# Two-layer LSTM with attention between layers and a feed-forward block

A Trainium2 kernel in raw Bass, and a series of changes to it. Each change is traced through the code, then its result is given.

Each engine runs its own block, and explicit semaphores order every access across engines. The tensor engine adds bias, input projections and recurrent products into PSUM gate banks, with the output-gate columns of both chunks of a pass in `bankV`; ScalarE applies the gate functions, and VectorE runs the cell scan and writes the new state to `ring`, `h_hi` and `h_lo`. Time runs in passes of `STEPS` (16) steps, two chunks of `CH` (8) steps each, with the first and sometimes the last pass unrolled around a `Fori` loop. Attention products, projections for the next chunk and the feed-forward block are placed between the recurrent steps. In `bankV` the output-gate bias is seeded, from the third chunk on, by a ScalarE copy (`seed_o`), and `add_zeros` keeps the tensor engine busy there without changing the sums.

## The inputs

The reference program's inputs, by name, type and shape:

~~~text
x: float32 [16, 128, 128]
cond_1024: float32 [16, 128]
L0_cond_Wx: float32 [128, 512]
L0_cond_Wh: float32 [128, 512]
L0_cond_b: float32 [512]
L0_attn_W_theta: float32 [32, 128]
L0_attn_W_phi: float32 [32, 128]
L0_attn_W_g: float32 [128, 128]
L0_cond2_Wx: float32 [128, 512]
L0_cond2_Wh: float32 [128, 512]
L0_cond2_b: float32 [512]
L0_ffn_W1: float32 [128, 512]
L0_ffn_b1: float32 [512]
L0_ffn_W2: float32 [512, 128]
L0_ffn_b2: float32 [128]
~~~

## The kernel

This version passes the check below. Parts that the changes do not touch are left out, as marked.

~~~python
import math
from contextlib import ExitStack
import concourse.bass as bass
from concourse import mybir
def build(nc, x, cond, l1_wx, l1_wh, l1_b, w_theta, w_phi, w_g,
          l2_wx, l2_wh, l2_b, f_w1, f_b1, f_w2, f_b2, out):
    f32 = mybir.dt.float32
    bf16 = mybir.dt.bfloat16
    f16 = mybir.dt.float16
    ALU = mybir.AluOpType
    ACT = mybir.ActivationFunctionType
    NB, T, D = x.shape
    H = D
    LAT = w_theta.shape[0]
    P = 128
    CH = P // NB
    NCH = T // CH
    ITER = NCH // 2
    STEPS = 2 * CH
    NJ = f_w1.shape[1] // P
    WARM1 = [0, 0, 0, 0, 1, 3, 1, 3]
    WARM2 = [0, 2, 1, 2, 2, 2, 2, 3]
    GI, GF, GO, GG = range(4)
    GATES = [GF, GG, GI, GO]
    GINNER = [GG, GI]
    SC_OUT = 1.0 / math.sqrt(D)
    Z_UNIT = 2.0 ** 10
    W_LOW, W_HIGH = 2.0 ** 8, 2.0 ** 18
    i32 = mybir.dt.int32
    EXPONENT = 0x7F800000
    ctx = ExitStack()
    with ctx:
        def sb(name, shape, dt=f32):
            return ctx.enter_context(nc.sbuf_tensor(name, shape, dt))
        def ps(name):
            return ctx.enter_context(nc.psum_tensor(name, [P, 512], f32))
        def sem(name):
            return ctx.enter_context(nc.semaphore(name))
# ... lines 39 to 128 left out
        gi_ready = [sem("gi_ready1"), sem("gi_ready2")]
        o_ready = [sem("o_ready1"), sem("o_ready2")]
        f_done = [sem("f_done1"), sem("f_done2")]
        scan_inputs = [sem("scan_inputs1"), sem("scan_inputs2")]
        h_inputs = [sem("h_inputs1"), sem("h_inputs2")]
        scale_made = [sem("scale_made1"), sem("scale_made2")]
        top_ready = [sem("top_ready1"), sem("top_ready2")]
        wh2_loaded = sem("wh2_loaded")
        units_set = sem("units_set")
        ring_cleared = sem("ring_cleared")
        o_done = [sem("o_done1"), sem("o_done2")]
        c_ready = [sem("c_ready1"), sem("c_ready2")]
        h_ready = [sem("h_ready1"), sem("h_ready2")]
        hi_ready = [sem("hi_ready1"), sem("hi_ready2")]
        lo_ready = [sem("lo_ready1"), sem("lo_ready2")]
        parts_ready = [sem("parts_ready1"), sem("parts_ready2")]
        hist_done = sem("hist_done")
        o_bias_ready = sem("o_bias_ready")
        o_bias_kept = sem("o_bias_kept")
        o_seeded = sem("o_seeded")
        rows_ready = sem("rows_ready")
        rows_cleared = sem("rows_cleared")
        rows_moved = [sem("rows_moved0"), sem("rows_moved1")]
        outer_ready = sem("outer_ready")
        p_kept = sem("p_kept")
        late_attn_ready = sem("late_attn_ready")
        batch_ready = sem("batch_ready")
        queries_ready = sem("queries_ready")
        queries_kept = sem("queries_kept")
        scores_ready = sem("scores_ready")
        scores_kept = sem("scores_kept")
        rows0_ready = sem("rows0_ready")
        rows0_kept = sem("rows0_kept")
        early_attn_ready = sem("early_attn_ready")
        x2_first = sem("x2_first")
        x2_done = sem("x2_done")
        xin_loaded = [sem("xin_loaded0"), sem("xin_loaded1")]
# ... lines 166 to 174 left out
        def gate_cols(g):
            return slice(g * H, (g + 1) * H)
        x_ctb = x.rearrange("b (c t) d -> c t b d", t=CH)
        out_tb = out.rearrange("b (c t) d -> c t b d", t=CH)
        def h_unit(layer):
            return scale[layer][:, 0:1]
        def w_unit(layer):
            return scale[layer][:, 1:2]
        def h_back(layer):
            return scale[layer][:, 2:3]
        def pair_back(layer):
            return scale[layer][:, 3:4]
        def part(layer, which, g):
            return wh_parts[layer][:, which, gate_cols(g)]
        def rest_of_first(g):
            nc.vector.scalar_tensor_tensor(out=part(0, 1, g), in0=wh[0][:, gate_cols(g)], scalar=w_unit(0),
                                           in1=part(0, 0, g), op0=ALU.mult, op1=ALU.subtract
                                           ).then_inc(parts_ready[0], 1)
        PARTS = [2 + 3, 3 + 2]
        SCALED = 10
        SET2 = 1 + 2 + 1 + 1 + 1
        def at(eng, value):
            return value if isinstance(value, int) else eng.snap(value)
        @block.sync
        def _(sp):
# ... lines 200 to 206 left out
            def move_rows(c, slot):
                sp.wait_ge(rows_kept, c + 3 + (c == NCH - 1))
                sp.dma_start(rows_t[c * CH:(c + 1) * CH, :, :], rows[:, slot, :]).then_inc(rows_moved[slot], 16)
            for c in range(NCH):
                if c < NCH - 1:
# ... lines 212 to 218 left out
            for slot in range(2):
                sp.sem_inc(xres_loaded[slot], 16)
                sp.sem_inc(xin_loaded[slot], 16)
            sp.wait_ge(x2_done, NB // 2)
            def bring(i, half):
                c = i * 2 + half
                sp.wait_ge(y_ready, c)
                sp.dma_start(xres[:, half:half + 1, :], x2T[:, bass.ds(c, 1), :]).then_inc(xres_loaded[half], 16)
                sp.wait_ge(x2_projected, c)
                sp.dma_start(xin[:, 1 - half:2 - half, :], x2T[:, bass.ds(c + 1, 1), :]
                             ).then_inc(xin_loaded[1 - half], 16)
            def store(c, slot, count):
                sp.wait_ge(y_copied, count + 1)
                sp.dma_start(out_tb[c], y_sb[:, slot, :]).then_inc(y_stored[slot], 16)
            sp.dma_start(xres[:, 1, :], x2T[:, 1, :]).then_inc(xres_loaded[1], 16)
            store(0, 0, 2)
            with sp.Fori(1, ITER) as i:
                bring(i, 0)
                c1 = sp.snap(i * 2 - 1)
                sp.wait_ge(y_copied, c1 + 3)
                sp.dma_start(out_tb[bass.ds(c1, 1)].rearrange("o t b d -> (o t) b d"), y_sb[:, 1, :]
                             ).then_inc(y_stored[1], 16)
                bring(i, 1)
                c2 = sp.snap(i * 2)
                sp.wait_ge(y_copied, c2 + 3)
                sp.dma_start(out_tb[bass.ds(c2, 1)].rearrange("o t b d -> (o t) b d"), y_sb[:, 0, :]
                             ).then_inc(y_stored[0], 16)
# ... lines 246 to 249 left out
        def _(pool):
# ... lines 251 to 268 left out
            pool.dma_start(b2[:], f_b2.unsqueeze(0).broadcast_to([P, D])).then_inc(weights2_loaded, 16)
            nc.gpsimd.memset(x2T[:, NCH, :], 0.0).then_inc(set2_ready, 1)
            nc.gpsimd.memset(rows[:, 0, :], 0.0).then_inc(rows_cleared, 1)
        UP_BANKS = [bankU, cell, gibank[0], fbank[0]]
        @block.tensor
        def _(pe):
            def gate_out(p, g):
                if g == GF:
                    return fbank[p][:, 0:P]
                if g == GO:
                    return bankV[:, (2 + p) * P:(3 + p) * P]
                return gibank[p][:, 0:2 * P].rearrange("p (t g b) -> p t g b", g=2, b=NB)[:, :, GINNER.index(g), :]
            def step_out(p, t, g):
                if g in (GF, GO):
                    return gate_out(p, g)[:, NB * t:NB * t + NB]
                c0 = (2 * t + GINNER.index(g)) * NB
                return gibank[p][:, c0:c0 + NB]
            def moving(tile, g):
                return tile if g in (GF, GO) else tile.rearrange("p (t b) -> p t b", b=NB)
            def bias_gate(layer, p, g):
                return nc.tensor.matmul(gate_out(p, g), bias[layer][:, gate_cols(g)],
                                        moving(ones[:, :], g),
                                        start=g in (GF, GG), stop=False, skip_group_check=True)
            def project_gate(layer, p, g, tile):
                return nc.tensor.matmul(gate_out(p, g), wx[layer][:, gate_cols(g)], moving(tile, g),
                                        start=False, stop=False, skip_group_check=True)
            def keep_warm(bank, n):
                for _ in range(n):
                    nc.tensor.matmul(bank[:, :], warm_w[:], warm_x[:], start=True, stop=True)
            def initial(layer, g):
                return nc.tensor.matmul(step_out(0, 0, g), wh[layer][:, gate_cols(g)], h0[:], start=False,
                                        stop=True, skip_group_check=True)
            def add_zeros(n, layer, count):
                pe.wait_ge(o_done[layer], count)
                for _ in range(n):
                    nc.tensor.matmul(bankV[:, :], zeros[:, 0:P], warm_x[:], start=False, stop=True,
                                     skip_group_check=True)
            def top_product(layer, out, made=2):
                pe.wait_ge(scale_made[layer], made)
                nc.tensor.matmul(out, ones[:], w_diag[:], start=True, stop=True).then_inc(top_ready[layer], 1)
            def step(layer, s, count, o_parts=None, seeded=None):
                p, t = s // CH, s % CH
                def passes(h, gs):
                    for g in gs:
                        for part in range(2):
                            last = nc.tensor.matmul(step_out(p, t, g), wh_parts[layer][:, part, gate_cols(g)],
                                                    h[:, (s - 1) % STEPS, :],
                                                    start=False, stop=True, skip_group_check=True)
                    return last
                pe.wait_ge(h_ready[layer], count)
                nc.tensor.matmul(step_out(p, t, GF), whf[layer][:], ring[:, (s - 1) % STEPS, :],
                                 start=False, stop=True, skip_group_check=True).then_inc(f_ready[layer], 1)
                pe.wait_ge(hi_ready[layer], count)
                passes(h_hi, [GG, GI])
                pe.wait_ge(lo_ready[layer], count)
                passes(h_lo, [GG, GI]).then_inc(gi_ready[layer], 1)
                if o_parts:
                    pe.wait_ge(parts_ready[layer], o_parts)
                if seeded is not None:
                    pe.wait_ge(o_seeded, seeded)
                passes(h_hi, [GO])
                passes(h_lo, [GO]).then_inc(o_ready[layer], 1)
            first_two = hist[:, 0:2, :].rearrange("p c n -> p (c n)")
            pe.wait_ge(consts_ready, 1)
# ... lines 333 to 336 left out
            pe.wait_ge(cond_loaded, 16)
            nc.tensor.transpose(bankY[:, 0:NB], cond_rows[:], ident[0:NB, 0:NB]).then_inc(cond_transposed, 1)
            pe.wait_ge(bias_ready, 1)
            bias_gate(0, 0, GG)
# ... lines 341 to 350 left out
            pe.wait_ge(wx_ready, 1)
            project_gate(0, 0, GG, xT[:, 0, :]).then_inc(gi_ready[0], 1)
            pe.wait_ge(consts_ready, 2)
            nc.tensor.matmul(bankV[:, :], zeros[:, 0:P], warm_x[:], start=True, stop=True, skip_group_check=True)
            bias_gate(0, 0, GO)
            initial(0, GO)
            project_gate(0, 0, GO, xT[:, 0, :]).then_inc(o_ready[0], 1)
            bias_gate(0, 0, GF)
            project_gate(0, 0, GF, xT[:, 0, :]).then_inc(f_ready[0], 1)
            pe.wait_ge(attn_w_loaded, 48)
            nc.tensor.matmul(bankY[:, 0:P], wtp[:, 1, :], wtp[:, 0, :], start=True, stop=True)
# ... lines 362 to 367 left out
            def row_products(half, bank):
                nc.tensor.matmul(bank[:, 0:2 * D], ring[:, CH * half:CH * half + CH, :].rearrange("p t b -> p (t b)"),
                                 proj[:].rearrange("p a n -> p (a n)"), start=True, stop=True).then_inc(rows_ready, 1)
            def score_products(c0, keys, q0, n):
                return nc.tensor.matmul(bankY[:, 2 * P + c0:2 * P + c0 + n], keys, queries[:, q0:q0 + n],
                                        start=True, stop=True)
            def early_attention(values, c0, q0, n):
                return nc.tensor.matmul(bankV[:, q0:q0 + n], values, scores[:, c0:c0 + n],
                                        start=False, stop=True, skip_group_check=True)
            def rhs(i, p):
                return xT[:, bass.ds(i * 2 + (p + 1), 1), :].rearrange("p c n -> p (c n)")
            def beside1(i, s, first=False, last=False):
                p, t = s // CH, s % CH
                if t == 0:
                    pe.wait_ge(rows_loaded[1 - p], i * 16 + 16 * (p + 1))
                    nc.tensor.transpose(bankU[:, 0:P], x_rows[:, 1 - p, :], ident[:]).then_inc(x_transposed, 1)
                if s == 2 and first:
                    pe.wait_ge(rows_kept, 1)
                    pe.sem_inc(rows_ready, 1)
                if t == 0 and not (first and s == 0):
                    pe.wait_ge(rows_kept, i * 2 + (p + 1))
                    row_products(1 - p, bankY)
                if t in (0, 1):
                    for g in (GATES[0:1], GATES[1:3])[t]:
                        bias_gate(int(last), 1 - p, g)
                if s == 1 and first:
                    pe.wait_ge(o_done[0], 2)
                    bias_gate(0, 1, GO).then_inc(o_bias_ready, 1)
                if t == 2:
                    pe.wait_ge(xT_kept, i * 2 + (p + 2))
                    nc.tensor.matmul(bankU[:, 0:2 * P], proj_at[:], first_two, start=True, stop=True
                                     ).then_inc(queries_ready, 1)
                if t == 4:
                    pe.wait_ge(queries_kept, i * 2 + (p + 1))
                    pe.wait_ge(rows_kept, i * 2 + (p + 2))
                    score_products(0, ring[:, CH * (1 - p):CH * (2 - p), :].rearrange("p t b -> p (t b)"), 0, 2 * P
                                   ).then_inc(scores_ready, 1)
                if t == 2 and not last:
                    project_gate(0, 1 - p, GF, rhs(i, p))
                if t == 3:
                    for g in GATES[1:]:
                        if g == GO:
                            pe.wait_ge(o_seeded, i * 2 + (p + 1))
                            pe.wait_ge(o_done[0], i * STEPS + (s + 1))
                        if last:
                            initial(1, g)
                        else:
                            project_gate(0, 1 - p, g, rhs(i, p))
                if s == 5 and first:
                    pe.wait_ge(scale_made[1], 5)
                keep_warm(bankU, WARM1[t])
                if t == 6:
                    pe.wait_ge(scores_kept, i * 2 + (p + 1))
                    pe.wait_ge(o_done[0], i * STEPS + (s + 1))
                    early_attention(rows[:, p, D:2 * D], 0, 0, 2 * P)
                elif t not in (0, 1, 3):
                    add_zeros(1, 0, i * STEPS + (s + 1))
            for s in range(STEPS):
                if s == 1:
                    pe.wait_ge(parts_ready[0], 4)
                if s > 0:
                    step(0, s, s, o_parts=PARTS[0] if s == 1 else None, seeded={2: 1, CH + 1: 2}.get(s))
                if s == 8:
                    pe.wait_ge(o_bias_kept, 1)
                beside1(0, s, first=True)
                if s == 4:
                    top_product(1, bankU[:, 2 * P:3 * P], 4)
                if s == 7:
                    pe.wait_ge(weights2_loaded, 96)
                    nc.tensor.matmul(bankU[:, 0:P], bias[1][:, gate_cols(GO)], ones[:], start=True, stop=True
                                     ).then_inc(o_bias_ready, 1)
            with pe.Fori(1, ITER - 1) as i:
                for s in range(STEPS):
                    step(0, s, i * STEPS + s, seeded=i * 2 + (s // CH + 1) if s % CH == 1 else None)
                    beside1(i, s)
            for s in range(STEPS):
                if s == CH:
                    pe.wait_ge(set2_ready, SET2)
                step(0, s, (ITER - 1) * STEPS + s, seeded=NCH - 1 + s // CH if s % CH == 1 else None)
                beside1(ITER - 1, s, last=s >= CH)
            last_keys = ring[:, CH:STEPS, :].rearrange("p t b -> p (t b)")
            pe.wait_ge(h_ready[0], T)
# ... lines 450 to 453 left out
            for g in GINNER:
                bias_gate(1, 1, g)
            pe.wait_ge(scores_kept, NCH + 1)
            pe.wait_ge(rows_kept, NCH + 2)
            early_attention(rows[:, 0, D:2 * D], 0, 0, P).then_inc(early_attn_ready, 1)
            pe.wait_ge(rows_kept, NCH + 3)
            bias_gate(1, 1, GF)
            pe.wait_ge(x2_first, 1)
            project_gate(1, 0, GG, x2T[:, 0, :])
            project_gate(1, 0, GI, x2T[:, 0, :]).then_inc(gi_ready[1], 1)
            project_gate(1, 0, GO, x2T[:, 0, :]).then_inc(o_ready[1], 1)
            project_gate(1, 0, GF, x2T[:, 0, :]).then_inc(f_ready[1], 1)
            pe.sem_inc(x2_projected, 1)
            pe.wait_ge(parts_ready[1], PARTS[1])
            def outer_pair(q):
                if q >= 1:
                    pe.wait_ge(p_kept, q)
                for k in range(2):
                    last = nc.tensor.matmul(bankU[:, P * k:P * k + P],
                                            rows_t[:, 2 * q + k, 0:D], rows_t[:, 2 * q + k, D:2 * D],
                                            start=True, stop=True)
                last.then_inc(outer_ready, 1)
            LATE = T - STEPS
            def attend_pair(q):
                pe.wait_ge(p_kept, q + 1)
                if q >= 1:
                    pe.wait_ge(x2_done, q)
                for k in range(2):
                    last = nc.tensor.matmul(bankY[:, LATE * k:LATE * k + LATE],
                                            p_batch[:, 2 * q + k, :],
                                            hist_late[:, 2 * q + k, :], start=True, stop=True)
                last.then_inc(late_attn_ready, 1)
            def ffn_up(half, j, bank=bankU):
                return nc.tensor.matmul(bank[:, P * j:P * j + P],
                                        w1[:, j * P:j * P + P],
                                        ring[:, CH * half:CH * half + CH, :].rearrange("p t b -> p (t b)"),
                                        start=True, stop=True)
            def ffn_down(j):
                return nc.tensor.matmul(bankY[:, 0:D], relu[:, j, :], w2[:, j, :], start=False, stop=(j == NJ - 1))
            def residual(x2):
                return nc.tensor.matmul(bankY[:, 0:D], x2, ident[:], start=True, stop=False)
            for s in range(STEPS):
                if s == 2:
                    pe.wait_ge(x2_first, 2)
                if s > 0:
                    step(1, s, s, seeded={4: NCH + 1, 12: NCH + 2}.get(s))
                if s == 0:
                    nc.tensor.matmul(bankU[:, 0:D], hist[:, 0, :], proj[:, 1, :], start=True, stop=True
                                     ).then_inc(rows0_ready, 1)
                    score_products(0, last_keys, P, P)
                    score_products(P, hist[:, 0, :], P, P).then_inc(scores_ready, 1)
                if s == 1:
                    pe.wait_ge(rows0_kept, 1)
                    pe.wait_ge(scores_kept, NCH + 2)
                    keep_warm(bankY, 2)
                    pe.wait_ge(o_done[1], 2)
                    early_attention(rows[:, 0, D:2 * D], 0, P, P)
                    early_attention(rows0[:], P, P, P).then_inc(early_attn_ready, 1)
                if s == 2:
                    pe.wait_ge(rows_moved[1], 16 * (ITER + 1))
                    pe.wait_ge(rows_moved[0], 16 * (ITER + 2))
                if 2 <= s < 2 + NB // 2:
                    outer_pair(s - 2)
                if s in (2, 3):
                    for g in (GATES[0:1], GATES[1:3])[s - 2]:
                        project_gate(1, 1, g, x2T[:, 1, :])
                if 4 <= s < 4 + NB // 2:
                    attend_pair(s - 4)
                if s == 4:
                    pe.wait_ge(o_seeded, NCH + 1)
                    pe.wait_ge(o_done[1], 5)
                    project_gate(1, 1, GO, x2T[:, 1, :]).then_inc(x2_projected, 1)
                if s in (8, 9, 12):
                    bias_gate(1, 0, {8: GF, 9: GG, 12: GI}[s])
                if s in (10, 11):
                    if s == 10:
                        pe.wait_ge(p_kept, NB // 2)
                    for j in (2 * s - 20, 2 * s - 19):
                        last = ffn_up(0, j)
                    if s == 11:
                        last.then_inc(hidden_ready, 2)
                if s == 12:
                    pe.wait_ge(x2_done, NB // 2)
                    project_gate(1, 0, GF, x2T[:, 2, :])
                    project_gate(1, 0, GG, x2T[:, 2, :])
                if s == 13:
                    project_gate(1, 0, GI, x2T[:, 2, :])
                    pe.wait_ge(o_seeded, NCH + 2)
                    pe.wait_ge(o_done[1], 14)
                    project_gate(1, 0, GO, x2T[:, 2, :]).then_inc(x2_projected, 1)
                if s == 14:
                    residual(x2T[:, 0, :])
                    pe.wait_ge(relu_done, 4 + 2)
                    ffn_down(0)
                    ffn_down(1)
                if s == 15:
                    pe.wait_ge(relu_done, 4 + 4)
                    ffn_down(2)
                    ffn_down(3).then_inc(y_ready, 2)
                if s in (2, 13, 14, 15):
                    add_zeros(1, 1, s + 1)
            with pe.Fori(1, ITER) as i:
                for s in range(STEPS):
                    p, t = s // CH, s % CH
                    step(1, s, i * STEPS + s, seeded=i * 2 + (p + NCH + 1) if t == 1 else None)
                    c = i * 2 + p
                    if t == 0:
                        pe.wait_ge(y_copied, c + 1)
                        keep_warm(bankY, 2)
                        for j in range(2):
                            ffn_up(1 - p, j)
                    if t == 1:
                        for j in range(2, 4):
                            last = ffn_up(1 - p, j)
                        last.then_inc(hidden_ready, 1)
                    if t == 2:
                        pe.wait_ge(xres_loaded[1 - p], i * 16 + 16)
                        pe.wait_ge(y_copied, c + 1)
                        residual(xres[:, 1 - p, :])
                    if t == 4:
                        pe.wait_ge(relu_done, c * 4 + 2)
                        ffn_down(0)
                        ffn_down(1)
                    if t == 5:
                        pe.wait_ge(relu_done, c * 4 + 4)
                        ffn_down(2)
                        ffn_down(3).then_inc(y_ready, 1)
                    if t == 2:
                        pe.wait_ge(xin_loaded[1 - p], i * 16 + 16)
                    if t in (2, 3, 6):
                        g = {2: GF, 3: GG, 6: GI}[t]
                        bias_gate(1, 1 - p, g)
                        project_gate(1, 1 - p, g, xin[:, 1 - p, :])
                    if t == 7:
                        pe.wait_ge(o_seeded, c + (NCH + 1))
                        pe.wait_ge(o_done[1], i * STEPS + (s + 1))
                        project_gate(1, 1 - p, GO, xin[:, 1 - p, :]).then_inc(x2_projected, 1)
                    if WARM2[t]:
                        add_zeros(WARM2[t], 1, i * STEPS + (s + 1))
            pe.wait_ge(xres_loaded[1], 16 * (ITER + 1))
            pe.wait_ge(y_copied, NCH + 1)
            residual(xres[:, 1, :])
            pe.wait_ge(hi_ready[1], T)
            for j in range(NJ):
                ffn_up(1, j, UP_BANKS[j]).then_inc(hidden_ready, 1)
            for j in range(NJ):
                if j % 2 == 0:
                    pe.wait_ge(relu_done, 4 * NCH + 1 + j // 2)
                else:
                    pe.wait_ge(relu_act_done, 1 + j // 2)
                last = ffn_down(j)
            last.then_inc(y_ready, 1)
        @block.scalar
        def _(act):
            act.dma_start(wh[0][:], l1_wh).then_inc(wh1_loaded, 16)
            act.dma_start(wx[0][:], l1_wx).then_inc(wx1_loaded, 16)
            act.wait_ge(ident_ready, 2)
            nc.scalar.activation(warm[:], ident[:, 0:1], ACT.Sigmoid)
            act.wait_ge(x_transposed, 1)
            nc.scalar.mul(xT[:, 0, :], bankU[:, 0:P], Z_UNIT).then_inc(xT_kept, 1)
            act.wait_ge(cond_transposed, 1)
            nc.scalar.mul(h0[:], bankY[:, 0:NB], Z_UNIT).then_inc(h0_kept, 1)
            def high_parts(layer):
                nc.scalar.mul(wh_parts[layer][:, 0, :], wh[layer][:], w_unit(layer)).then_inc(parts_ready[layer], 1)
            def keep_proj(k):
                if k == 0:
                    act.wait_ge(proj_ready, 1)
                    act.wait_ge(scale_made[0], SCALED)
                    nc.scalar.mul(proj[:, 0, :], bankY[:, 0:P], pair_back(0))
                    nc.scalar.mul(proj[:, 1, :], bankY[:, P:2 * P], h_back(0))
                else:
                    nc.scalar.mul(proj_at[:], bankY[:, 2 * P:3 * P], pair_back(0)).then_inc(rows_kept, 1)
            def set_layer2(s):
                if s == 4:
                    act.wait_ge(weights2_loaded, 96)
                    nc.scalar.mul(wx[1][:, 0:3 * H], wx[1][:, 0:3 * H], Z_UNIT).then_inc(set2_ready, 1)
                if s == 5:
                    nc.scalar.mul(wx[1][:, gate_cols(GG)], wx[1][:, gate_cols(GG)], 2.0 * Z_UNIT).then_inc(set2_ready, 1)
                    nc.scalar.mul(bias[1][:, gate_cols(GG)], bias[1][:, gate_cols(GG)], 2.0).then_inc(set2_ready, 1)
                if s == 6:
                    act.wait_ge(scale_made[1], 2)
                    nc.scalar.mul(wh[1][:, gate_cols(GG)], wh[1][:, gate_cols(GG)], 2.0).then_inc(set2_ready, 1)
                if s == 12:
                    act.wait_ge(scale_made[1], SCALED + 2)
# ... lines 638 to 641 left out
                if s == 14:
                    nc.scalar.mul(whf[1][:], wh[1][:, gate_cols(GF)], w_unit(1)).then_inc(parts_ready[1], 1)
                if s == 15:
                    nc.scalar.mul(w1[:], w1[:], h_back(1)).then_inc(set2_ready, 1)
            def step(layer, s, n, first=False, opening=False):
                p, t = s // CH, s % CH
                n1 = n + 1
                if opening:
                    act.sem_inc(f_done[layer], 1)
                else:
                    act.wait_ge(f_ready[layer], n1)
                    nc.scalar.activation(fgate[:], fbank[p][:, NB * t:NB * t + NB],
                                         ACT.Sigmoid, scale=1.0 / Z_UNIT).then_inc(f_done[layer], 1)
                if first:
                    act.wait_ge(wh_ready, 1)
                    act.wait_ge(scale_made[0], SCALED - 2)
                    high_parts(0)
                act.wait_ge(gi_ready[layer], n1)
                nc.scalar.activation(gi_slots,
                                     gibank[p][:, 2 * NB * t:2 * NB * (t + 1)].rearrange("p (g b) -> p g b", g=2),
                                     ACT.Tanh, scale=0.5 / Z_UNIT).then_inc(scan_inputs[layer], 1)
                act.wait_ge(o_ready[layer], n1)
                nc.scalar.activation(ogate[:], bankV[:, (2 + p) * P + NB * t:(2 + p) * P + NB * t + NB],
                                     ACT.Sigmoid, scale=1.0 / Z_UNIT).then_inc(o_done[layer], 1)
                act.wait_ge(c_ready[layer], n1)
                nc.scalar.activation(tanhc, c_psum, ACT.Tanh,
                                     scale=0.5).then_inc(h_inputs[layer], 1)
            def keep_rows(slot, i, c, bank=bankY):
                act.wait_ge(rows_moved[slot], i * 16 + 16)
                act.wait_ge(rows_ready, c + 1)
                nc.scalar.copy(rows[:, slot, :], bank[:, 0:2 * D]).then_inc(rows_kept, 1)
            def keep_bias(layer, out):
                act.wait_ge(o_bias_ready, layer + 1)
                nc.scalar.copy(o_bias[layer][:], out).then_inc((o_seeded, o_bias_kept)[layer], 1)
            def seed_o(layer, p):
                nc.scalar.copy(bankV[:, (3 - p) * P:(4 - p) * P], o_bias[layer][:]).then_inc(o_seeded, 1)
            def beside1(i, s, first=False, last=False):
                p, t = s // CH, s % CH
                if first and s == 1:
                    keep_bias(0, bankV[:, 3 * P:4 * P])
                if first and s == 7:
                    keep_bias(1, bankU[:, 0:P])
                if t == 0 and not (first and s == 0):
                    seed_o(int(last), p)
                if t == 1:
                    c = at(act, i * 2 + (p + 1))
                    act.wait_ge(x_transposed, i * 2 + (p + 2))
                    nc.scalar.mul(xT[:, bass.ds(c, 1), :].rearrange("p c n -> p (c n)"),
                                  bankU[:, 0:P], Z_UNIT).then_inc(xT_kept, 1)
                if t == 2 and s == 2 and first:
                    act.wait_ge(rows_cleared, 1)
                    nc.scalar.copy(same_batch[:].rearrange("p (c n) -> p c n", c=2),
                                   bankY[:, 3 * P:4 * P].unsqueeze(1).broadcast_to([P, 2, P])).then_inc(rows_kept, 1)
                elif t == 2:
                    keep_rows(p, i, i * 2 + p)
                if t == 3:
                    act.wait_ge(queries_ready, i * 2 + (p + 1))
                    nc.scalar.copy(queries[:], bankU[:, 0:2 * P]).then_inc(queries_kept, 1)
            for s in range(STEPS):
                step(0, s, s, first=s == 0, opening=s == 0)
# ... lines 702 to 713 left out
            act.wait_ge(rows_ready, NCH + 1)
            nc.scalar.copy(rows[:, 0, D:2 * D], bankU[:, D:2 * D]).then_inc(rows_kept, 1)
            act.wait_ge(rows_ready, NCH + 2)
            nc.scalar.copy(rows[:, 0, 0:D], fbank[1][:, 0:D]).then_inc(rows_kept, 1)
            for s in range(STEPS):
                step(1, s, s, opening=s == 0)
                if s == 0:
                    act.wait_ge(rows0_ready, 1)
                    nc.scalar.copy(rows0[:], bankU[:, 0:D]).then_inc(rows0_kept, 1)
                if s in (3, 11):
                    seed_o(1, s // CH)
# ... lines 725 to 739 left out
        def _(dve):
# ... lines 741 to 757 left out
            def most_of(out, cols, layer, loaded):
                dve.wait_ge(loaded, 16)
                nc.vector.tensor_reduce(out, wh[layer][:, cols], axis=mybir.AxisListType.X, op=ALU.max,
                                        apply_absolute_value=True).then_inc(scale_made[layer], 1)
            def spread_most(layer, made):
                dve.wait_ge(scale_made[layer], made)
                nc.vector.tensor_scalar(w_diag[:], ident[:], w_most[layer][:], 1.0 / Z_UNIT, ALU.mult,
                                        ALU.mult).then_inc(scale_made[layer], 1)
            def top_of(layer, top):
                dve.wait_ge(top_ready[layer], 1)
                nc.vector.tensor_reduce(w_top[:], top, axis=mybir.AxisListType.X, op=ALU.max
                                        ).then_inc(scale_made[layer], 1)
            def power_of(layer, made):
                dve.wait_ge(scale_made[layer], made)
                nc.vector.tensor_tensor(out=w_pow[:].bitcast(i32), in0=w_top[:].bitcast(i32), in1=exponent[:],
                                        op=ALU.bitwise_and).then_inc(scale_made[layer], 1)
                dve.wait_ge(scale_made[layer], made + 1)
                nc.vector.tensor_scalar(w_pow[:], w_pow[:], W_LOW, W_HIGH, ALU.max, ALU.min
                                        ).then_inc(scale_made[layer], 1)
            def inverse_of(layer, made):
                dve.wait_ge(scale_made[layer], made)
                nc.vector.tensor_tensor(out=w_inv[:].bitcast(i32), in0=w_pow[:].bitcast(i32), in1=exponent[:],
                                        op=ALU.bitwise_xor).then_inc(scale_made[layer], 1)
            def units_of(layer, made):
                nc.vector.tensor_scalar(scale[layer][:, 0:1], w_pow[:], 2.0 ** 5 / W_LOW, None,
                                        ALU.mult).then_inc(scale_made[layer], 1)
                dve.wait_ge(scale_made[layer], made)
                nc.vector.tensor_scalar(scale[layer][:, 1:3], units[:], w_inv[:], None,
                                        ALU.mult).then_inc(scale_made[layer], 1)
            def fills_of(layer, made):
                dve.wait_ge(scale_made[layer], made)
                nc.vector.tensor_scalar(unit_fill[layer][:], ones[:, 0:NB], h_unit(layer), 1.0 / Z_UNIT,
                                        ALU.mult, ALU.mult).then_inc(scale_made[layer], 1)
                nc.vector.tensor_scalar(scale[layer][:, 3:4], h_back(layer), h_back(layer), SC_OUT,
                                        ALU.mult, ALU.mult).then_inc(scale_made[layer], 1)
# ... lines 793 to 812 left out
            rest_of_first(GG)
            def step(layer, s, n, first=False, opening=False):
                n1 = n + 1
                if not opening:
                    dve.wait_ge(f_done[layer], n1)
                    nc.vector.tensor_tensor(out=fc_slots, in0=fgate[:], in1=c_psum,
                                            op=ALU.mult).then_inc(scan_inputs[layer], 1)
                dve.wait_ge(scan_inputs[layer], n * 2 + 2)
                nc.vector.tensor_tensor_scan(out=c_scan, data0=scan_mul, data1=scan_add, initial=0.0,
                                             op0=ALU.mult, op1=ALU.add).then_inc(c_ready[layer], 1)
                if first:
                    rest_of_first(GI)
                dve.wait_ge(o_done[layer], n1)
                nc.vector.tensor_tensor(out=ogate_h[:], in0=ogate[:], in1=unit_fill[layer][:],
                                        op=ALU.mult).then_inc(h_inputs[layer], 1)
                dve.wait_ge(h_inputs[layer], n * 2 + 2)
                nc.vector.tensor_tensor(out=ring[:, s, :], in0=tanhc, in1=ogate_h[:],
                                        op=ALU.mult).then_inc(h_ready[layer], 1)
                nc.vector.tensor_tensor(out=h_hi[:, s, :], in0=tanhc, in1=ogate_h[:],
                                        op=ALU.mult).then_inc(hi_ready[layer], 1)
                dve.wait_ge(hi_ready[layer], n1)
                nc.vector.tensor_tensor(out=h_lo[:, s, :], in0=ring[:, s, :], in1=h_hi[:, s, :],
                                        op=ALU.subtract).then_inc(lo_ready[layer], 1)
                if first:
                    rest_of_first(GO)
            def keep_scores(n):
                nc.vector.tensor_tensor(out=scores[:, 0:n], in0=bankY[:, 2 * P:2 * P + n], in1=same_batch[:, 0:n],
                                        op=ALU.mult).then_inc(scores_kept, 1)
            def early_x2(c):
                dve.wait_ge(early_attn_ready, c + 1)
                nc.vector.scalar_tensor_tensor(out=x2T[:, c, :], in0=xT[:, c, :], scalar=1.0 / Z_UNIT,
                                               in1=bankV[:, P * c:P * c + P], op0=ALU.mult, op1=ALU.add
                                               ).then_inc(x2_first, 1)
            def beside1(i, s):
                p, t = s // CH, s % CH
                if t == 5:
                    dve.wait_ge(scores_ready, i * 2 + (p + 1))
                    keep_scores(2 * P)
                if t == CH - 1:
                    kept = ring[:, CH * p:CH * p + CH, :]
                    if isinstance(i, int):
                        out = hist[:, p, :].rearrange("p (t b) -> p t b", b=NB)
                    else:
                        out = hist_late[:, :, bass.ds(i * STEPS + (p * CH - STEPS), CH)].rearrange("p b t -> p t b")
                    nc.vector.tensor_copy(out, kept).then_inc(hist_done, 1)
            def rest_of_second(cols):
                dve.wait_ge(parts_ready[1], 2)
                nc.vector.tensor_tensor(out=wh_parts[1][:, 1, cols], in0=wh_rest[:, cols], in1=wh_parts[1][:, 0, cols],
                                        op=ALU.subtract).then_inc(parts_ready[1], 1)
# ... lines 862 to 897 left out
            def late_x2(q):
                dve.wait_ge(late_attn_ready, q + 1)
                nc.vector.scalar_tensor_tensor(out=late(x2T)[:, 2 * q:2 * q + 2],
                                               in0=late(xT)[:, 2 * q:2 * q + 2], scalar=1.0 / Z_UNIT,
                                               in1=bankY[:, 0:2 * (T - STEPS)].rearrange(
                                                   "p (b c t) -> p b c t", b=2, t=CH),
                                               op0=ALU.mult, op1=ALU.add).then_inc(x2_done, 1)
            def late(tile):
                return tile[:, 2:NCH, :].rearrange("p c (t b) -> p b c t", b=NB)
            dve.sem_inc(y_copied, 2)
            dve.sem_inc(relu_done, 4)
            def relu_block(j, bank=bankU):
                nc.vector.tensor_scalar(relu[:, j, :], bank[:, P * j:P * j + P],
                                        b1[:, j:j + 1], 0.0, ALU.add, ALU.max).then_inc(relu_done, 1)
# ... lines 912 to 955 left out
_INS = ['x', 'cond_1024', 'L0_cond_Wx', 'L0_cond_Wh', 'L0_cond_b', 'L0_attn_W_theta', 'L0_attn_W_phi', 'L0_attn_W_g',
        'L0_cond2_Wx', 'L0_cond2_Wh', 'L0_cond2_b', 'L0_ffn_W1', 'L0_ffn_b1', 'L0_ffn_W2', 'L0_ffn_b2']
def kernel(**inputs):
# ... lines 959 to 964 left out
    for name in _INS:
        a = _np.ascontiguousarray(inputs[name])
        arrays[f"in_{name}_dram"] = a
        args.append(nc.dram_tensor(f"in_{name}_dram", a.shape, _mybir.dt.from_np(a.dtype), kind="ExternalInput").ap())
    x = inputs['x']
    out = nc.dram_tensor("out_0_dram", tuple(x.shape), _mybir.dt.float32, kind="ExternalOutput").ap()
# ... lines 971 to 974 left out
~~~

## The check

Each version is built for the chip and then run in the instruction-level simulator with its race detector on. The run must end, and the outputs must be finite and agree with the reference within bounds. A version can fail by a data race (a PSUM bank conflict among them), a semaphore race, a deadlock, NaN or inf, wrong values, a read of memory that it has not written, or a refusal by the build. The simulator fills memory that was never written with NaN and refuses most reads of bytes that still belong to an earlier tile.

## Change 1, to the kernel above

~~~diff
--- before.py
+++ after.py
@@ -514,17 +514,15 @@
                     pe.wait_ge(rows_moved[0], 16 * (ITER + 2))
                 if 2 <= s < 2 + NB // 2:
                     outer_pair(s - 2)
-                if s in (2, 3):
-                    for g in (GATES[0:1], GATES[1:3])[s - 2]:
-                        project_gate(1, 1, g, x2T[:, 1, :])
+                if s == 1:
+                    pe.wait_ge(rows0_kept, 1)
+                    pe.wait_ge(scores_kept, NCH + 2)
+                    early_attention(rows[:, 0, D:2 * D], 0, P, P)
+                    early_attention(rows0[:], P, P, P).then_inc(early_attn_ready, 1)
+                if s == 4:
+                    pe.wait_ge(x2_first, 2)
                 if 4 <= s < 4 + NB // 2:
                     attend_pair(s - 4)
-                if s == 4:
-                    pe.wait_ge(o_seeded, NCH + 1)
-                    pe.wait_ge(o_done[1], 5)
-                    project_gate(1, 1, GO, x2T[:, 1, :]).then_inc(x2_projected, 1)
-                if s in (8, 9, 12):
-                    bias_gate(1, 0, {8: GF, 9: GG, 12: GI}[s])
                 if s in (10, 11):
                     if s == 10:
                         pe.wait_ge(p_kept, NB // 2)
@@ -532,15 +530,11 @@
                         last = ffn_up(0, j)
                     if s == 11:
                         last.then_inc(hidden_ready, 2)
-                if s == 12:
+                if s == 13:
                     pe.wait_ge(x2_done, NB // 2)
-                    project_gate(1, 0, GF, x2T[:, 2, :])
-                    project_gate(1, 0, GG, x2T[:, 2, :])
-                if s == 13:
-                    project_gate(1, 0, GI, x2T[:, 2, :])
-                    pe.wait_ge(o_seeded, NCH + 2)
-                    pe.wait_ge(o_done[1], 14)
-                    project_gate(1, 0, GO, x2T[:, 2, :]).then_inc(x2_projected, 1)
+                    for g in GATES:
+                        last = project_gate(1, 0, g, x2T[:, 2, :])
+                    last.then_inc(x2_projected, 1)
                 if s == 14:
                     residual(x2T[:, 0, :])
                     pe.wait_ge(relu_done, 4 + 2)
@@ -550,16 +544,19 @@
                     pe.wait_ge(relu_done, 4 + 4)
                     ffn_down(2)
                     ffn_down(3).then_inc(y_ready, 2)
-                if s in (2, 13, 14, 15):
-                    add_zeros(1, 1, s + 1)
+                if s in (2, 3):
+                    keep_warm(bankY, 2)
+                if s == 12:
+                    pe.wait_ge(x2_done, NB // 2 - 1)
+                    keep_warm(bankV, 2)
+                if s >= 14:
+                    keep_warm(bankV, 1)
             with pe.Fori(1, ITER) as i:
                 for s in range(STEPS):
                     p, t = s // CH, s % CH
-                    step(1, s, i * STEPS + s, seeded=i * 2 + (p + NCH + 1) if t == 1 else None)
+                    step(1, s, i * STEPS + s)
                     c = i * 2 + p
                     if t == 0:
-                        pe.wait_ge(y_copied, c + 1)
-                        keep_warm(bankY, 2)
                         for j in range(2):
                             ffn_up(1 - p, j)
                     if t == 1:
@@ -580,16 +577,13 @@
                         ffn_down(3).then_inc(y_ready, 1)
                     if t == 2:
                         pe.wait_ge(xin_loaded[1 - p], i * 16 + 16)
-                    if t in (2, 3, 6):
-                        g = {2: GF, 3: GG, 6: GI}[t]
+                    if t in (2, 3, 6, 7):
+                        g = {2: GF, 3: GG, 6: GI, 7: GO}[t]
                         bias_gate(1, 1 - p, g)
-                        project_gate(1, 1 - p, g, xin[:, 1 - p, :])
+                        last = project_gate(1, 1 - p, g, xin[:, 1 - p, :])
                     if t == 7:
-                        pe.wait_ge(o_seeded, c + (NCH + 1))
-                        pe.wait_ge(o_done[1], i * STEPS + (s + 1))
-                        project_gate(1, 1 - p, GO, xin[:, 1 - p, :]).then_inc(x2_projected, 1)
-                    if WARM2[t]:
-                        add_zeros(WARM2[t], 1, i * STEPS + (s + 1))
+                        last.then_inc(x2_projected, 1)
+                    keep_warm(bankV, WARM2[t])
             pe.wait_ge(xres_loaded[1], 16 * (ITER + 1))
             pe.wait_ge(y_copied, NCH + 1)
             residual(xres[:, 1, :])
~~~

The change rewrites the second layer's PE schedule: `bias_gate` and `project_gate` calls move or go, `early_attention` calls appear again at `s == 1`, `keep_warm(bankV, ...)` replaces `add_zeros`, and waits on `o_seeded` go. Two things are to be checked: whether `bankV` columns still to be read survive `keep_warm`, and whether each sum in `bankV` and the gate banks receives every term exactly once.

`keep_warm` issues `nc.tensor.matmul(bank[:, :], warm_w[:], warm_x[:], start=True, stop=True)`, which replaces all 512 columns. At `s == 12`, `bankV[:, 3 * P:4 * P]` holds the GO sums that the `ogate` activation still reads for `t` = 5 to 7. `keep_warm(bankV, 2)` destroys them, but it is issued eleven steps after `s == 1`, where the other place breaks.

At `s == 1` the two `early_attention` calls into `bankV[:, P:2 * P]` are now issued twice, each time with `start=False`. `early_attn_ready` is 1 before the loop; the first pair makes it 2, the second 3. `early_x2(1)` waits for `c + 1`, which is 2, then reads `bankV[:, P * c:P * c + P]`.

Between the two pairs stand only the waits on `rows0_kept` and `scores_kept`, both already met; `x2_first` is awaited at `s == 2`. VectorE's read and the second pair's writes are therefore unordered in one bank, a collision by the Trainium skill's page "PSUM — Partial Sum Buffer", and the attention term is added twice.

Verdict: it fails with a data race.

Result: the version failed with a data race.

~~~text
PsumBankConflict: PSUM bank conflict (core 0): DVE READ(bankV) and the earlier PE WRITE(bankV) both use PSUM bank 6, partitions 0-31, and nothing orders them: the earlier instruction is PE instruction #2094 and engine DVE is only synchronized with PE instructions through #2092. Two engines may not access one 2048-byte PSUM bank within the same 32-partition quadrant at the same time, reads included and whether or not their bytes overlap (here partitions 0-127 on PE and 0-127 on DVE): the bank is one single-ported RAM per partition and the hardware does not arbitrate. On trn2 the NEFF runs to completion and NRT reports TRAINIUM_NC_ERROR_TYPE_PSUM_COLLISION (NRT_EXEC_COMPLETED_WITH_ERR, code 1004), a colliding read can return corrupted data and a colliding Activation or DVE write is mostly dropped; measured for every pairing of a PE write, an Activation read or write and a DVE read or write in one block, clean across quadrants and across banks. Order the two with a semaphore wait, or put them on different banks. (neuron-cc's scheduler fences such pairs, in a pass concourse does not run; Tile serializes the accesses to each PSUM bank.)
[cut]
~~~

## Change 2, to the kernel above

~~~diff
--- before.py
+++ after.py
@@ -144,7 +144,6 @@
         parts_ready = [sem("parts_ready1"), sem("parts_ready2")]
         hist_done = sem("hist_done")
         o_bias_ready = sem("o_bias_ready")
-        o_bias_kept = sem("o_bias_kept")
         o_seeded = sem("o_seeded")
         rows_ready = sem("rows_ready")
         rows_cleared = sem("rows_cleared")
@@ -427,8 +426,6 @@
                     pe.wait_ge(parts_ready[0], 4)
                 if s > 0:
                     step(0, s, s, o_parts=PARTS[0] if s == 1 else None, seeded={2: 1, CH + 1: 2}.get(s))
-                if s == 8:
-                    pe.wait_ge(o_bias_kept, 1)
                 beside1(0, s, first=True)
                 if s == 4:
                     top_product(1, bankU[:, 2 * P:3 * P], 4)
@@ -503,9 +500,9 @@
                     score_products(0, last_keys, P, P)
                     score_products(P, hist[:, 0, :], P, P).then_inc(scores_ready, 1)
                 if s == 1:
+                    keep_warm(bankY, 2)
                     pe.wait_ge(rows0_kept, 1)
                     pe.wait_ge(scores_kept, NCH + 2)
-                    keep_warm(bankY, 2)
                     pe.wait_ge(o_done[1], 2)
                     early_attention(rows[:, 0, D:2 * D], 0, P, P)
                     early_attention(rows0[:], P, P, P).then_inc(early_attn_ready, 1)
@@ -672,7 +669,9 @@
                 nc.scalar.copy(rows[:, slot, :], bank[:, 0:2 * D]).then_inc(rows_kept, 1)
             def keep_bias(layer, out):
                 act.wait_ge(o_bias_ready, layer + 1)
-                nc.scalar.copy(o_bias[layer][:], out).then_inc((o_seeded, o_bias_kept)[layer], 1)
+                kept = nc.scalar.copy(o_bias[layer][:], out)
+                if layer == 0:
+                    kept.then_inc(o_seeded, 1)
             def seed_o(layer, p):
                 nc.scalar.copy(bankV[:, (3 - p) * P:(4 - p) * P], o_bias[layer][:]).then_inc(o_seeded, 1)
             def beside1(i, s, first=False, last=False):
~~~

The change deletes the semaphore `o_bias_kept` with its wait at `s == 8`, and moves `keep_warm(bankY, 2)` ahead of the waits on `rows0_kept` and `scores_kept`. Two things are to be checked: whether `keep_bias(1, ...)` has read `bankU[:, 0:P]` before the tensor engine next writes it, and whether `keep_scores` has read its `bankY` columns before `keep_warm` writes them.

`keep_bias(1, bankU[:, 0:P])` runs on ScalarE at `s == 7`, behind its `step`, and waits for `o_bias_ready` at 2. The tensor engine's matmul into `bankU[:, 0:P]` at `s == 7` gives that count. The tensor engine then enters `step(0, 8, 8)`, which waits for `h_ready[0]`, `hi_ready[0]` and `lo_ready[0]` at 8. VectorE raises these in its step 7 once `h_inputs[0]` is 16, which needs ScalarE only as far as the `tanhc` activation, queued ahead of the copy.

`beside1(0, 8, first=True)` has `t == 0`. After a wait on `rows_loaded[0]` at 32, which guards `x_rows`, it transposes into `bankU[:, 0:P]`. With `pe.wait_ge(o_bias_kept, 1)` deleted, no wait covers the copy, so the transpose can write the very columns that ScalarE is reading.

In the second layer, `keep_warm(bankY, 2)` precedes the wait on `scores_kept`, so that wait no longer guards the read by `keep_scores`. The tensor engine gets there only after all first-layer steps, so `bankU` is met first.

Verdict: it fails with a data race.

Result: the version failed with a data race.

~~~text
PsumBankConflict: PSUM bank conflict (core 0): PE WRITE(bankU) and the earlier Activation READ(bankU) both use PSUM bank 5, partitions 0-31, and nothing orders them: the earlier instruction is Activation instruction #49 and engine PE is only synchronized with Activation instructions through #48. Two engines may not access one 2048-byte PSUM bank within the same 32-partition quadrant at the same time, reads included and whether or not their bytes overlap (here partitions 0-127 on Activation and 0-127 on PE): the bank is one single-ported RAM per partition and the hardware does not arbitrate. On trn2 the NEFF runs to completion and NRT reports TRAINIUM_NC_ERROR_TYPE_PSUM_COLLISION (NRT_EXEC_COMPLETED_WITH_ERR, code 1004), a colliding read can return corrupted data and a colliding Activation or DVE write is mostly dropped; measured for every pairing of a PE write, an Activation read or write and a DVE read or write in one block, clean across quadrants and across banks. Order the two with a semaphore wait, or put them on different banks. (neuron-cc's scheduler fences such pairs, in a pass concourse does not run; Tile serializes the accesses to each PSUM bank.)
[cut]
~~~

## Change 3, to the kernel above

~~~diff
--- before.py
+++ after.py
@@ -420,8 +420,8 @@
                     pe.wait_ge(scores_kept, i * 2 + (p + 1))
                     pe.wait_ge(o_done[0], i * STEPS + (s + 1))
                     early_attention(rows[:, p, D:2 * D], 0, 0, 2 * P)
-                elif t not in (0, 1, 3):
-                    add_zeros(1, 0, i * STEPS + (s + 1))
+                elif t not in (0, 3) and not (first and s == 1):
+                    add_zeros(1 + (t == 1), 0, i * STEPS + (s + 1))
             for s in range(STEPS):
                 if s == 1:
                     pe.wait_ge(parts_ready[0], 4)
~~~

In the first layer `beside1` now also calls `add_zeros` at `t == 1`, with two matmuls, except at `s == 1` of the first pass. Two things are to be checked: whether every `bankV` access by `seed_o`, `keep_bias` and the `ogate` activation is ordered against these matmuls, and whether the added wait on `o_done[0]` can be met without work that the tensor engine issues later.

`seed_o` writes `bankV` on ScalarE at `t == 0`. At `t == 1` the tensor engine's `step` waits for `o_seeded`: 2 at `s == 9` of the first pass, `i * 2 + (s // CH + 1)` in the loop, `NCH - 1 + s // CH` in the last pass. `add_zeros` follows that wait. `keep_bias(0, ...)` reads `bankV` at the excluded `s == 1`, and `step(0, 2, ...)` waits for it through `o_seeded` at 1; `keep_bias(1, ...)` reads `bankU`.

`add_zeros` waits for `o_done[0]` at `i * STEPS + (s + 1)`, so this step's `ogate` read is over. The next read, and the next `seed_o` behind it, need an `o_ready[0]` from a later matmul; the Trainium skill's page "TensorE: Matmul & The Clock Gate" has matmuls complete in program order. With `zeros` and `start=False` the sums stay unchanged.

For the added wait, `ogate` of step n needs `f_ready[0]`, `gi_ready[0]` and `o_ready[0]` at n + 1, all incremented in `step` ahead of `beside1`. ScalarE's earlier `tanhc` and `seed_o` are already done, as `step` waited for `lo_ready[0]` and `o_seeded`. No later matmul is needed: at `t == 1` the tensor engine goes on to the next `step`, which waits for `h_ready[0]`, and VectorE raises that only behind the same `o_done[0]`.

Verdict: it passes the check.

Result: the version passed the check.
